# A change to a kernel

A Trainium2 kernel in raw Bass. Each change is traced through the code before it is run; then its result is given, and at the end why.

## The inputs

From the reference program:

~~~python
kernel_name = 'mk_macaron_d1_jaxref_r8_190ac3'
~~~

The reference program's inputs, by name, type and shape:

~~~text
L0_attn_queries: float32 [16, 256, 128]
L0_attn_keys: float32 [1, 512, 128]
L0_attn_values: float32 [1, 512, 128]
L0_attn_Wq_w: float32 [128, 128]
L0_attn_Wq_b: float32 [128]
L0_attn_Wk_w: float32 [128, 128]
L0_attn_Wk_b: float32 [128]
L0_attn_Wv_w: float32 [128, 128]
L0_attn_Wv_b: float32 [128]
L0_ffn_ln_scale: float32 [128]
L0_ffn_ln_bias: float32 [128]
L0_ffn_gate_w: float32 [8, 128]
L0_ffn_Wg: float32 [8, 128, 256]
L0_ffn_Wu: float32 [8, 128, 256]
L0_ffn_Wd: float32 [8, 256, 128]
L0_ffn_sWg: float32 [128, 256]
L0_ffn_sWu: float32 [128, 256]
L0_ffn_sWd: float32 [256, 128]
~~~

## The kernel

This version passes the check below. Parts that the changes do not touch are left out, as marked.

~~~python
from contextlib import ExitStack
import numpy as np
import concourse.bass as bass
from concourse import mybir
F32 = mybir.dt.float32
F32R = mybir.dt.float32r
ALU = mybir.AluOpType
ACT = mybir.ActivationFunctionType
AX = mybir.AxisListType
P = 128
NB, S, H = 16, 256, 128
KEYS, NH, DH = 512, 16, 8
NE, TOPK, INTER = 8, 2, 256
LN_EPS, TOPK_EPS = 1e-5, 1e-5
GT = 4
GTOK = GT * P
NG = NB * S // GTOK
EXP = NE + 1
STEPS = 2 * EXP
KB = KEYS // P
HI, HJ = 4, 4
WCOLS = 2 * INTER + 2 * H
LAG = 3
PRE = 6
RAW = 3
QROWS = 96
LN_VAR = 7
RT, RT_SILU = 27, 7
RING_KINDS = ("S", "PROJ", "YT", "MT")
IN_G, IN_C, IN_K = 4 * 16, 3 * 16, 8 * 16
POOL_SETS = 8
NUM_MOVES, DEN_MOVES = 16 * 8, 16 * 4
def build(nc, d):
    with ExitStack() as ctx:
        def sb(name, shape, dt=F32):
            return ctx.enter_context(nc.sbuf_tensor(name, shape, dt))
        def sem(name):
            return ctx.enter_context(nc.semaphore(name))
        psum = ctx.enter_context(nc.psum_tensor("psum", [P, 8, 512], F32))
# ... lines 40 to 65 left out
        ones = sb("ones", [P, P])
        lower = sb("lower", [P, NE, NE])
        expert_ind = sb("expert_ind", [P, NE])
        expert_sel = sb("expert_sel", [P, NE, P], F32R)
# ... lines 70 to 80 left out
        silu = sb("silu", [P, 2, GTOK])
# ... lines 82 to 91 left out
        bk = sb("bk", [QROWS, HI])
        bv = sb("bv", [P, H])
        head_ind = sb("head_ind", [P, HJ])
        q_stack = sb("q_stack", [P, HI, GTOK], F32R)
        k_parts = q_stack
# ... lines 97 to 101 left out
        k_fp, keysT, valuesT = probs[0:QROWS, 0, :, :], probs[:, 1, 0, :], probs[:, 1, 1, :]
# ... lines 103 to 107 left out
        in_g, in_c, in_k = sem("in_gates"), sem("in_consts"), sem("in_attention")
        in_x = [sem(f"in_x{g}") for g in range(NG)]
        in_w = [sem(f"in_w{r}") for r in range(RAW)]
        gates_scaled, ones_set, pool_set, sel_set = sem("gates_scaled"), sem("ones_set"), sem("pool_set"), sem("sel_set")
# ... lines 112 to 114 left out
        k_ready, k_rounded, k_split, k_stacked = sem("k_ready"), sem("k_rounded"), sem("k_split"), sem("k_stacked")
        wq_rounded, wq_split, v_ready, v_padded, sums_read = (sem("wq_rounded"), sem("wq_split"), sem("v_ready"),
                                                              sem("v_padded"), sem("sums_read"))
# ... lines 118 to 136 left out
        G_BANK, U_BANK, BC_BANK, OUT_BANK, Z_BANK, R_BANK = (0, 1), (2, 3), 4, 5, 6, 7
        S_BANK, ACC_BANK, M_BANK = (0, 2), 4, (6, 7, 5)
        GS_BANK = 5
        def bank(b, rows=P):
            return psum[0:rows, b, :]
        def of_group(buf, g):
            return buf[:, bass.ds(g, 1), :].rearrange("p a n -> p (a n)")
        block = ctx.enter_context(nc.Block())
        def ffn_windows(eng, window, ph):
            window(0, 0, PRE, False)
            if ph == 0:
                window(0, PRE, PRE + STEPS, False)
            with eng.Fori(1 - ph, NG - 1) as g:
                window(g, PRE, PRE + STEPS, False)
            window(NG - 1, PRE, STEPS, True)
        def is_first(g):
            return isinstance(g, int) and g == 0
        def expert_at(k):
            return RAW - 1 if k == 0 else RAW + k // 2 if k % 2 == 1 and k < 2 * (EXP - RAW) else None
        def group_step(g, k):
            return (g + 1, k - STEPS) if k >= STEPS else (g, k)
        AT_STATS, AT_VAR, AT_SHIFT, AT_STATS2, AT_VAR2 = 12, 14, 16, 19, 21
        AT_NORM, AT_COPY, AT_ROUTE_SILU = 16, 19, 28
        AT_RSTD, AT_TURN, AT_SPLIT, AT_RSTD2, AT_LOGITS = 7, 9, 10, 11, 11
        AT_ROUTE, ROUTE_PARTS = 24, 14
        AT_ROUTE_TURN, AT_ROUTE_COPY = 19, 20
        AT_KEYS, AT_VALUES, AT_PARTS = 11, 15, 18
        AT_OUT, AT_OUT_TURN, AT_UPDATE = STEPS + LAG, STEPS + LAG + 1, STEPS + LAG + 2
        AV_LAG = 2
        AT_RECIP, AT_POST = 3, 8
        FIRST, PER_GROUP = HI * KB, HI * KB
        def att_events(k, end):
            dg, r = divmod(k, HI * KB)
            i, kb = divmod(r, KB)
            u = HI * dg + i
            ahead = u + (2 if kb == KB - 1 else 1)
            m = [] if ahead >= HI * end else [("M", ahead, (kb + 1) % GT, j) for j in range(HJ)]
            out = m[:2]
            if dg + 1 < end:
                norm = {0: ("LNS", 0), 1: ("LNS", 1), 2: ("LNS", 2), 3: ("LNS", 3), 5: ("LNN", 0), 6: ("LNN", 1), 7: ("YT", 0), 8: ("YT", 1)}
                out += [(name, dg + 1, part) for name, part in [norm[r]]] if r in norm else []
            if kb == (1 if i == HI - 2 else 0) and u + 2 < HI * end:
                out += [("PROJ", u + 2)]
            out += [("AV", k - AV_LAG)]
# ... lines 181 to 190 left out
        def number(events, start):
            out = []
            for ev in events:
                out.append((*ev, start) if ev[0] in RING_KINDS or ev[0] == "SA" else ev)
                start += ev[0] in RING_KINDS
            return out
        EARLY_USES = 4
# ... lines 198 to 201 left out
        EARLY_MAXIMA = 2 * (STEPS + 2 - 11)
# ... lines 203 to 212 left out
        RING = sum(e[0] in RING_KINDS for e in middle)
# ... lines 214 to 219 left out
        RING_END = sum(e[0] in RING_KINDS for e in final)
        assert RING % 2 == 0
        def ring_uses(events):
            mt, sc = {}, {}
            for ev in opening + (events if events is not opening else []):
                if ev[0] == "MT":
                    mt[ev[1]] = ev[-1]
                if ev[0] == "S" and ev[3] == 1:
                    sc[ev[1] * KB + ev[2]] = ev[-1]
            return mt, sc
        def ring_bank(use):
            if use < EARLY_USES - RING0:
                return (Z_BANK, R_BANK)[(RING0 + use) % 2]
            return S_BANK[(RING0 + use) % 2]
        def m_bank(r, first):
            def of(r):
                if first and r < EARLY_MAXIMA:
                    return M_BANK[r % 2]
                return M_BANK[1 if r % 64 == 63 else r % 64 % 3]
            return of(r), next((q for q in range(r - 1, -1, -1) if of(q) == of(r)), None)
        def att_windows(eng, window):
            window(0, opening)
            with eng.Fori(0, NG - 2) as g:
                window(g, middle)
            window(NG - 2, final)
        def load_expert(eng, e):
            if e >= RAW:
                eng.wait_ge(w_split, e - RAW + 1)
            wg, wu, wd = (d["sWg"], d["sWu"], d["sWd"]) if e == 0 else (d["Wg"][e - 1], d["Wu"][e - 1], d["Wd"][e - 1])
            r = e % RAW
            eng.dma_start(w_raw[:, r, 0:INTER], wg).then_inc(in_w[r], 16)
            eng.dma_start(w_raw[:, r, INTER:2 * INTER], wu).then_inc(in_w[r], 16)
            eng.dma_start(w_raw[:, r, 2 * INTER:].rearrange("p (i n) -> p i n", i=2),
                          wd.rearrange("(i p) n -> p i n", i=2)).then_inc(in_w[r], 16)
        @block.sync
        def _(sp):
            def load_x(g):
                sp.dma_start(x[:, g, :].rearrange("p (b n) -> p b n", b=2),
                             d["x"][2 * g:2 * g + 2].rearrange("b (p t) f -> p b (t f)", t=2)).then_inc(in_x[g], 16)
            def load(to, of, done):
                sp.dma_start(to, d[of]).then_inc(done, 16)
            load_x(0)
            for to, of in ((ident[:], "c_ident"), (gate_t[:], "gate_t"), (ln_scale[:], "ln_scale"), (ln_bias[:], "ln_bias")):
                load(to, of, in_g)
            load(expert_ind[:], "c_expert", in_c)
            load(lower[:].rearrange("p e f -> p (e f)"), "c_lower", in_c)
            load_expert(sp, 1)
            load(head_ind[:], "c_head", in_c)
            load_expert(sp, 2)
            for to, of in ((wk[:].rearrange("p i c -> p (i c)"), "wk"), (keysT, "keysT"), (wvT[:], "wvT"), (valuesT, "valuesT"),
                           (wq_raw.rearrange("p i c -> p (i c)"), "wq"), (bq[:], "bq"), (bk[:], "bk"), (bv[:], "bv")):
                load(to, of, in_k)
            load_x(1)
            for e in range(RAW, EXP):
                load_expert(sp, e)
            for g in range(2, NG):
                load_x(g)
            half = 2 * DH
            def place(g):
                sp.wait_ge(x_attended, g)
                for n, of in ((0, acc_a), (1, acc_b)):
                    sp.wait_ge(acc_copied, 2 * g + (n + 1))
                    for i in range(2):
# ... lines 283 to 291 left out
                for j in range(HJ):
                    sp.dma_start(rden[32 * j:32 * j + 32, :],
                                 d["recip"][:, j, :].unsqueeze(1).broadcast_to([HI, DH, GTOK])).then_inc(rden_placed, 16)
            with sp.Fori(0, NG) as g:
                place(g)
# ... lines 297 to 303 left out
        def _(pe):
            mm = nc.tensor.matmul
            def three(out, w, wl, m, ml, start, stop):
                mm(out, w, m, start=start, stop=False)
                mm(out, w, ml, start=False, stop=False)
                return mm(out, wl, m, start=False, stop=stop)
            def turn(out, in_):
                return nc.tensor.transpose(out, in_, ident[:])
            pe.wait_ge(in_g, IN_G)
            pe.wait_ge(ones_set, 1)
            pe.wait_ge(gates_scaled, 2)
            mm(psum[:, GS_BANK, 0:2 * NE], ones[:], gate_s[:].rearrange("p a e -> p (a e)"),
               start=True, stop=True).then_inc(gates_summed, 1)
            def ffn(ph):
                base, groups = ph * NG * STEPS, ph * NG
                def prep_z(g):
                    pe.wait_ge(ln_done, g + 2 * groups + 1)
                    if not is_first(g):
                        pe.wait_ge(x_updated, g + groups - 1)
                    for t in range(GT):
                        last = turn(psum[:, Z_BANK, t * P:(t + 1) * P], z[:, t, :])
                    last.then_inc(z_turned, 1)
                def prep_logits(g):
                    pe.wait_ge(z_copied, g + groups + 1)
                    pe.wait_ge(route_copied, g + groups)
                    for t in range(GT):
                        last = mm(psum[:, R_BANK, t * NE:(t + 1) * NE], zT[:, t * P:(t + 1) * P], gate_s[:, 0, :],
                                  start=True, stop=True)
                    last.then_inc(logits_ready, 1)
                def turn_route(g):
                    pe.wait_ge(rt_step, g * RT + (groups * RT + RT))
                    for t in range(GT):
                        last = turn(psum[:, R_BANK, t * P:(t + 1) * P], route[:, t, :].bitcast(F32))
                    last.then_inc(route_turned, 1)
                def project_keys(i):
                    pe.wait_ge(in_k, IN_K)
                    if i == 0:
                        pe.wait_ge(z_copied, 2)
                    else:
                        pe.wait_ge(k_ready, 2 * i)
                    mm(bank(Z_BANK, QROWS), wk[:, i, :], keysT, start=True, stop=True).then_inc(k_projected, 1)
                def project_values():
                    pe.wait_ge(k_ready, 2 * HI)
                    for kb in range(KB):
                        last = mm(psum[:, Z_BANK, kb * H:(kb + 1) * H], valuesT[:, kb * P:(kb + 1) * P], wvT[:],
                                  start=True, stop=True)
                    last.then_inc(v_projected, 1)
# ... lines 351 to 369 left out
                def down(g, s):
                    n = g * STEPS + (s + base)
                    e, i = divmod(s, 2)
                    pe.wait_ge(lo_ready, n + 1)
                    if s == 0:
                        pe.wait_ge(out_copied, g + groups)
                    if ph == 1 and is_first(g) and s == 0:
                        pe.wait_ge(acc_copied, 2 * NG)
                    c = 2 * INTER + i * H
                    three(bank(OUT_BANK), w_hi[:, e, c:c + H], w_lo[:, e, c:c + H], h_hi[:, s % LAG, :],
                          h_lo[:, s % LAG, :], s == 0, s == STEPS - 1).then_inc(down_done, 1)
                def broadcast(g, s):
                    e = s // 2 - 1
                    if ph == 0 and e == 0:
                        pe.wait_ge(sel_set, 1)
                    if e == 0:
                        pe.wait_ge(route_copied, g + groups + 1)
                    pe.wait_ge(h_ready, g * (2 * NE) + (groups * 2 * NE + 2 * e))
                    mm(bank(BC_BANK), expert_sel[:, e, :], of_group(route_T, g % 2),
                       start=True, stop=True).then_inc(bc_ready, 1)
                def finish(g, last_group):
                    pe.wait_ge(out_copied, g + groups + 1)
                    if last_group:
                        pe.wait_ge(h_ready, (groups + NG) * 2 * NE)
                    else:
                        pe.wait_ge(z_copied, g + groups + 2)
                    if ph == 0 and is_first(g):
                        pe.wait_ge(v_ready, 1)
                    for t in range(GT):
                        last = turn(psum[:, BC_BANK if last_group else Z_BANK, t * P:(t + 1) * P], out_T[:, t * P:(t + 1) * P])
                    last.then_inc(out_turned, 1)
                def window(g, k0, k1, last):
                    for k in range(k0, k1):
# ... lines 403 to 405 left out
                            down(*group_step(g, k - LAG))
                        if ph == 0 and k == 2:
                            turn_route(g)
                        if s >= 2 and s % 2 == 0:
                            broadcast(gg, s)
                        if not last:
                            if k == AT_TURN:
                                prep_z(g + 1)
                            if k == AT_LOGITS:
                                prep_logits(g + 1)
                            if k == AT_ROUTE_TURN:
                                turn_route(g + 1)
                            if k == AT_OUT_TURN:
                                finish(g, False)
                        if ph == 0 and is_first(g):
                            if AT_KEYS <= k < AT_KEYS + HI:
                                project_keys(k - AT_KEYS)
                            if k == AT_VALUES:
                                project_values()
                        if last and ph == 0:
                            attend(0, beside.get(k, []))
                    if last:
                        for k in range(STEPS, STEPS + LAG):
                            down(g, k - LAG)
                            if ph == 0:
                                attend(0, beside.get(k, []))
                        finish(g, True)
                def run():
                    if ph == 1:
                        pe.wait_ge(s_freed, RING * (NG - 2) + RING0 + RING_END)
                    ffn_windows(pe, window, ph)
                return {"turn": lambda: prep_z(0), "logits": lambda: prep_logits(0), "turn_route": lambda: turn_route(0), "run": run}
            first, second = ffn(0), ffn(1)
            def attend(g0, events):
                mt_use, s_use = ring_uses(events)
                def claim(use):
                    if use >= 2 - RING0:
                        pe.wait_ge(s_freed, g0 * RING + (RING0 + use - 1))
                    return ring_bank(use)
                for ev in events:
                    kind, use = ev[0], ev[-1]
# ... lines 447 to 518 left out
            first["logits"]()
            pe.wait_ge(sums_read, 1)
            first["run"]()
            att_windows(pe, attend)
            second["run"]()
        @block.scalar
        def _(act):
# ... lines 526 to 528 left out
            def round_expert(e):
                act.wait_ge(in_w[e % RAW], 48 * (e // RAW + 1))
                nc.scalar.copy(w_hi[:, e, :], w_raw[:, e % RAW, :]).then_inc(w_rounded, 1)
            def normalise(g, half):
                for t in (2 * half, 2 * half + 1):
                    last = nc.scalar.activation(z[:, t, :], of_group(x, g)[:, t * H:(t + 1) * H], ACT.Identity,
                                                bias=shift[:, t:t + 1], scale=rstd[:, t:t + 1])
                if half == 1:
                    last.then_inc(ln_done, 1)
            def ffn(ph):
                base, groups = ph * NG * STEPS, ph * NG
                def norm(g, half):
                    act.wait_ge(ln_shift, g + (2 * groups + 1))
                    act.wait_ge(z_turned, g + groups)
                    act.wait_ge(ln_var2, g * LN_VAR + groups * LN_VAR)
                    if ph == 1:
                        act.wait_ge(y_added, NG)
                    normalise(g, half)
                def copy_z(g, part):
                    act.wait_ge(z_turned, g + groups + 1)
                    if part == 0:
                        nc.scalar.copy(of_group(zT_hi, g % 2), bank(Z_BANK)).then_inc(z_rounded, 1)
                        return
                    act.wait_ge(z_split, g + groups)
                    act.wait_ge(logits_ready, g + groups)
                    if ph == 1:
                        act.wait_ge(y_split, 2 * NG)
                    nc.scalar.copy(zT[:], bank(Z_BANK)).then_inc(z_copied, 1)
                def route_silu(g, func=ACT.Silu):
                    act.wait_ge(rt_step, g * RT + (groups * RT + RT_SILU))
                    nc.scalar.activation(r_silu[:], r_c[:], func).then_inc(rt_silu, 1)
                def prepare(g, place):
                    if place - AT_NORM in (0, 1):
                        norm(g, place - AT_NORM)
                    if place - AT_COPY in (0, 1):
                        copy_z(g, place - AT_COPY)
                    if place == AT_ROUTE_SILU:
                        route_silu(g)
                def stack_keys(n):
                    if n < HI * HJ:
                        i, j = divmod(n, HJ)
                        nc.scalar.activation(k_stack[:, i, j, :], k_parts[:, i, :].bitcast(F32), ACT.Copy,
                                             scale=head_ind[:, j:j + 1]).then_inc(k_stacked, 1)
                def copy_route(g):
                    act.wait_ge(route_turned, g + groups + 1)
                    nc.scalar.copy(of_group(route_T, g % 2), bank(R_BANK)).then_inc(route_copied, 1)
                def copy_out(g):
                    act.wait_ge(down_done, g * STEPS + (base + STEPS))
                    act.wait_ge(out_turned, g + groups)
                    nc.scalar.copy(out_T[:], bank(OUT_BANK)).then_inc(out_copied, 1)
                def gates(g, s):
                    n = g * STEPS + (s + base)
                    act.wait_ge(gate_ready, n + 1)
                    if not (ph == 0 and is_first(g) and s < 2):
                        act.wait_ge(up_used, n - 1)
                    nc.scalar.activation(silu[:, s % 2, :], bank(G_BANK[s % 2]), ACT.Silu).then_inc(silu_ready, 1)
                def round_h(g, s):
                    n = g * STEPS + (s + base)
                    if s < 2:
                        act.wait_ge(up_used, n + 1)
                    else:
                        act.wait_ge(h_ready, g * (2 * NE) + (groups * 2 * NE + s - 1))
                    if not (ph == 0 and is_first(g) and s < LAG):
                        act.wait_ge(down_done, n - (LAG - 1))
                    nc.scalar.copy(h_hi[:, s % LAG, :], h[:, s % LAG, :]).then_inc(hi_ready, 1)
                def window(g, k0, k1, last):
                    for k in range(k0, k1):
                        if last and ph == 0:
                            attend(0, beside.get(k - 1, []))
                            if k == PRE:
                                act.wait_ge(k_split, HI + 1)
                                act.wait_ge(in_c, IN_C)
                        if k == AT_OUT:
                            copy_out(g)
                        if not last and k == AT_ROUTE_COPY:
                            copy_route(g + 1)
                        gates(*group_step(g, k))
                        if last and ph == 0:
                            stack_keys(2 * (k - PRE))
                        if not last:
                            prepare(g + 1, 2 * k)
                        if ph == 0 and k == 0:
                            route_silu(g)
                        if k >= 1:
                            round_h(*group_step(g, k - 1))
                        if last and ph == 0:
                            stack_keys(2 * (k - PRE) + 1)
                        if ph == 0 and k == 2:
                            copy_route(g)
                        if ph == 0 and is_first(g):
                            if expert_at(k) is not None:
                                round_expert(expert_at(k))
                            if 0 <= k - AT_KEYS - 1 < HI:
                                i = k - AT_KEYS - 1
                                act.wait_ge(in_k, IN_K)
                                act.wait_ge(k_projected, i + 1)
                                act.wait_ge(k_split, 1)
                                nc.scalar.activation(k_fp[:, i, :], bank(Z_BANK, QROWS), ACT.Relu,
                                                     bias=bk[:, i:i + 1]).then_inc(k_ready, 1)
                                nc.scalar.activation(k_parts[0:QROWS, i, :], bank(Z_BANK, QROWS), ACT.Relu,
                                                     bias=bk[:, i:i + 1]).then_inc(k_ready, 1)
                            if k == AT_VALUES + 3:
                                act.wait_ge(v_ready, 1)
                                act.wait_ge(pool_set, POOL_SETS)
                                v_heads = v_fp.rearrange("p k (j i c) -> p k i j c", i=HI, j=HJ)
                                for i in range(HI):
                                    c = DH * (i % 2)
                                    nc.scalar.activation(v_pad[:, :, i, :, c:c + DH], v_heads[:, :, i, :, :],
                                                         ACT.Relu).then_inc(v_padded, 1)
                        if not last:
                            prepare(g + 1, 2 * k + 1)
                    if last:
                        round_h(g, STEPS - 1)
                        copy_out(g)
                def open_norm():
                    for half in range(2):
                        norm(0, half)
                def open_copy():
                    for part in range(2):
                        copy_z(0, part)
                return {"norm": open_norm, "copy": open_copy, "exp": lambda: route_silu(0, ACT.Exp), "copy_route": lambda: copy_route(0), "run": lambda: ffn_windows(act, window, ph)}
            first, second = ffn(0), ffn(1)
            def attend(g0, events):
                for ev in events:
                    kind, use = ev[0], ev[-1]
                    if kind == "NEXT" and ev[1] in second:
                        second[ev[1]]()
                    if kind in RING_KINDS:
                        act.wait_ge(s_filled, g0 * RING + (RING0 + use + 1))
                        b = ring_bank(use)
                    if kind == "LNN":
                        g = g0 + ev[1]
                        if ev[2] == 0:
                            act.wait_ge(ln_shift, g + (NG + 1))
                            act.wait_ge(y_added, g)
                        normalise(g, ev[2])
                    elif kind == "S":
                        _, u, kb, jp, _ = ev
                        k = u * KB + kb
                        if k >= 2 and jp == 0:
                            act.wait_ge(av_done, g0 * 16 + (k - 1))
                        nc.scalar.activation(probs[:, kb % 2, 2 * jp:2 * jp + 2, :], psum[:, b:b + 2, :], ACT.Exp,
                                             scale=float(DH) ** -0.5).then_inc(s_freed, 1)
                    elif kind == "PROJ":
                        u = ev[1]
                        if u >= 2:
                            act.wait_ge(q_ready, g0 * HI + (u - 1))
                        if is_first(g0) and u < HI:
                            act.wait_ge(k_stacked, HJ * (u + 1))
                        nc.scalar.activation(q_stack[0:QROWS, u % HI, :], bank(b, QROWS), ACT.Relu,
                                             bias=bq[:, u % HI:u % HI + 1]).then_inc(q_rounded, 1)
                        nc.scalar.activation(q_fp[:, u % 2, :], psum[0:32, b, :], ACT.Relu,
                                             bias=bq[0:32, u % HI:u % HI + 1]).then_inc(s_freed, 1)
                    elif kind == "YT":
                        _, dg, half, _ = ev
                        act.wait_ge(y_split, g0 * 2 + 2 * dg)
                        cols = slice(2 * half * P, 2 * (half + 1) * P)
                        nc.scalar.copy(yT_hi[:, cols], psum[:, b, 0:2 * P]).then_inc(y_rounded, 1)
                        nc.scalar.copy(zT[:, cols], psum[:, b, 0:2 * P]).then_inc(s_freed, 1)
                    elif kind == "MT":
                        nc.scalar.copy(q_stack[QROWS:P, ev[1] % HI, :], psum[QROWS:P, b, :]).then_inc(s_freed, 1)
                    elif kind == "EVAC":
                        n = ev[1]
                        act.wait_ge(av_done, g0 * 16 + 8 * (n + 1))
                        act.wait_ge(num_placed, g0 * NUM_MOVES + NUM_MOVES * (n // 2))
                        act.wait_ge(den_placed, g0 * DEN_MOVES + DEN_MOVES * (n // 2))
                        nc.scalar.copy(acc_b if n % 2 else acc_a, bank(ACC_BANK)).then_inc(acc_copied, 1)
            first["norm"]()
            round_expert(0)
            first["copy"]()
            round_expert(1)
            first["run"]()
            att_windows(act, attend)
            second["run"]()
        @block.vector
        def _(dve):
            tt, ts = nc.vector.tensor_tensor, nc.vector.tensor_scalar
            stt, cp = nc.vector.scalar_tensor_tensor, nc.vector.tensor_copy
            def spread(v, n):
                return v.unsqueeze(2).broadcast_to([P, GT, n])
            nc.vector.memset(ones[:], 1.0).then_inc(ones_set, 1)
            def moments(rows, stat_sem, tiles=range(GT)):
                for t in tiles:
                    nc.vector.bn_stats(stats[:, t, :], rows[:, t * H:(t + 1) * H]).then_inc(stat_sem, 1)
            def variance_part(n, stat_sem, var_sem, mean_out, part):
                mean_e, mean_o, m2_e, m2_o = (stats[:, :, c] for c in (1, 4, 2, 5))
                total, apart, apart2, m2, var = (ln_tmp[:, c, :] for c in range(5))
                if part == 0:
# ... lines 717 to 720 left out
                    dve.wait_ge(var_sem, n * LN_VAR + 3)
                    ts(mean_out[:], total, 0.5, None, ALU.mult).then_inc(var_sem, 1)
                    stt(out=apart2, in0=apart, scalar=0.25, in1=apart, op0=ALU.mult, op1=ALU.mult).then_inc(var_sem, 1)
                    ts(var, m2, 1.0 / H, LN_EPS, ALU.mult, ALU.add).then_inc(var_sem, 1)
                else:
                    dve.wait_ge(var_sem, n * LN_VAR + 6)
                    tt(var_eps[:], var, apart2, ALU.add).then_inc(var_sem, 1)
            def shift_of(n):
                dve.wait_ge(ln_rstd, n + 1)
                stt(out=shift[:], in0=mean[:], scalar=-1.0, in1=rstd[:], op0=ALU.mult, op1=ALU.mult).then_inc(ln_shift, 1)
            def ffn(ph):
                base, groups = ph * NG * STEPS, ph * NG
                def prep_stats(g, half):
                    if ph == 0 and isinstance(g, int) and half == 0:
                        dve.wait_ge(in_x[g], 16)
                    if ph == 1 and half == 0:
                        dve.wait_ge(x_attended, g + 1)
                    moments(of_group(x, g), ln_stat, (2 * half, 2 * half + 1))
                def prep_var(g, part):
                    variance_part(g + 2 * groups, ln_stat, ln_var, mean, part)
                def prep_shift(g):
                    shift_of(g + 2 * groups)
                def prep_stats2(g, half):
                    dve.wait_ge(ln_done, g + (2 * groups + 1))
                    moments(z[:].rearrange("p t f -> p (t f)"), ln_stat2, (2 * half, 2 * half + 1))
                def prep_var2(g, part):
                    variance_part(g + groups, ln_stat2, ln_var2, mean2, part)
                def prep_route(g, part, by_exp=False):
                    n = g + groups
                    def done(ins):
                        ins.then_inc(rt_step, 1)
                    def after(step):
                        dve.wait_ge(rt_step, n * RT + step)
# ... lines 754 to 832 left out
                def prepare(g, place):
                    if place - AT_STATS in (0, 1):
                        prep_stats(g, place - AT_STATS)
                    if place - AT_VAR in (0, 1):
                        prep_var(g, place - AT_VAR)
                    if place == AT_SHIFT:
                        prep_shift(g)
                    if place - AT_STATS2 in (0, 1):
                        prep_stats2(g, place - AT_STATS2)
                    if place - AT_VAR2 in (0, 1):
                        prep_var2(g, place - AT_VAR2)
                    if 0 <= place - AT_ROUTE < ROUTE_PARTS:
                        prep_route(g, place - AT_ROUTE)
                def product(g, s, between):
                    n = g * STEPS + (s + base)
                    dve.wait_ge(up_ready, n + 1)
                    dve.wait_ge(silu_ready, n + 1)
                    if not (ph == 0 and is_first(g) and s < LAG):
                        dve.wait_ge(lo_ready, n - (LAG - 1))
                    if s < 2:
                        tt(h[:, s % LAG, :], silu[:, s % 2, :], bank(U_BANK[s % 2]), ALU.mult).then_inc(up_used, 1)
                        between()
                    else:
                        dve.wait_ge(h_ready, g * (2 * NE) + (groups * 2 * NE + s - 2))
                        tt(act_up[:], silu[:, s % 2, :], bank(U_BANK[s % 2]), ALU.mult).then_inc(up_used, 1)
                        between()
                        dve.wait_ge(bc_ready, g * NE + (groups * NE + s // 2))
                        dve.wait_ge(up_used, n + 1)
                        tt(h[:, s % LAG, :], act_up[:], bank(BC_BANK), ALU.mult).then_inc(h_ready, 1)
                def update(g, last_group):
                    dve.wait_ge(out_turned, g + groups + 1)
                    stt(out=of_group(x, g), in0=bank(BC_BANK if last_group else Z_BANK), scalar=0.5, in1=of_group(x, g),
                        op0=ALU.mult, op1=ALU.add).then_inc(x_updated, 1)
                def window(g, k0, k1, last):
                    for k in range(k0, k1):
                        if last and ph == 0:
                            attend(0, beside.get(k - 1, []))
                        def between():
                            if not last:
                                prepare(g + 1, 2 * k)
                        product(*group_step(g, k), between)
                        if not last:
                            prepare(g + 1, 2 * k + 1)
                        if ph == 0 and k < 2:
                            for part in range(4 + 5 * k, 9 + 5 * k):
                                prep_route(g, part)
                        if ph == 0 and is_first(g):
                            if expert_at(k) is not None:
                                split_expert(expert_at(k))
                            if k == AT_VALUES + 2:
                                add_bias()
                            if 0 <= k - AT_PARTS < HI:
                                split_keys(k - AT_PARTS)
                            if k == AT_PARTS + HI:
                                split_queries()
                            if k == PRE + STEPS - 1:
                                for x_g in range(2, NG):
                                    dve.wait_ge(in_x[x_g], 16)
                        if ph == 1 and k == 2:
                            reciprocals(NG - 1)
                        if not last:
                            if k == AT_UPDATE:
                                update(g, False)
                    if last:
                        if ph == 0:
                            for k in range(STEPS - 1, STEPS + LAG):
                                attend(0, beside.get(k, []))
                        update(g, True)
                def open_route():
                    for part in range(ROUTE_PARTS if ph == 1 else 4):
                        prep_route(0, part, ph == 1)
                def open_stats():
                    for part in range(2):
                        prep_stats(0, part)
                    for part in range(2):
                        prep_var(0, part)
                def open_stats2():
                    for part in range(2):
                        prep_stats2(0, part)
                    for part in range(2):
                        prep_var2(0, part)
                return {"stats": open_stats, "norm": lambda: prep_shift(0), "stats2": open_stats2, "route": open_route, "run": lambda: ffn_windows(dve, window, ph)}
            first, second = ffn(0), ffn(1)
            def split_expert(e):
                dve.wait_ge(w_rounded, e + 1)
                tt(w_lo[:, e, :], w_raw[:, e % RAW, :], w_hi[:, e, :].bitcast(F32), ALU.subtract).then_inc(w_split, 1)
            def split_keys(i):
                dve.wait_ge(k_ready, 2 * i + 2)
                tt(k_parts[32:64, i, :], k_fp[32:64, i, :], k_parts[32:64, i, :].bitcast(F32), ALU.subtract).then_inc(k_split, 1)
            def add_bias():
                dve.wait_ge(in_k, IN_K)
                dve.wait_ge(v_projected, 1)
                tt(v_fp, bank(Z_BANK).rearrange("p (k c) -> p k c", k=KB), bv[:].unsqueeze(1).broadcast_to([P, KB, H]),
                   ALU.add).then_inc(v_ready, 1)
            def split_queries():
                cp(wq_hi[:], wq_raw).then_inc(wq_rounded, 1)
                dve.wait_ge(wq_rounded, 1)
                tt(wq_lo[:], wq_raw, wq_hi[:].bitcast(F32), ALU.subtract).then_inc(wq_split, 1)
            def reciprocals(g):
                dve.wait_ge(den_placed, g * DEN_MOVES + DEN_MOVES)
                nc.vector.reciprocal(den_c[:], den_c[:]).then_inc(recip_done, 1)
            first["stats"]()
            dve.wait_ge(in_g, IN_G)
            ts(gate_s[:, 0, :], gate_t[:], ln_scale[:], None, ALU.mult).then_inc(gates_scaled, 1)
            ts(gate_s[:, 1, :], gate_t[:], ln_bias[:], None, ALU.mult).then_inc(gates_scaled, 1)
            first["norm"]()
            split_expert(0)
            dve.wait_ge(gates_summed, 1)
            cp(gate_sum[:].rearrange("p a e -> p (a e)"), psum[:, GS_BANK, 0:2 * NE]).then_inc(sums_read, 1)
            first["stats2"]()
            dve.wait_ge(in_c, IN_C)
            for e in range(NE):
                last = ts(expert_sel[:, e, :], ones[:], expert_ind[:, e:e + 1], None, ALU.mult)
            last.then_inc(sel_set, 1)
            dve.wait_ge(sums_read, 1)
            first["route"]()
            split_expert(1)
            def attend(g0, events):
                mt_use, _ = ring_uses(events)
                for ev in events:
                    kind = ev[0]
                    if kind == "NEXT" and ev[1] in second:
                        second[ev[1]]()
                    if kind == "M":
                        _, u, qt, j = ev
                        r = 16 * u + 4 * qt + j
                        dve.wait_ge(m_filled, g0 * 64 + (r + 1))
                        b, _ = m_bank(r, is_first(g0))
                        nc.vector.tensor_reduce(neg_max[:, u % 2, qt, j:j + 1], bank(b), AX.X, ALU.max,
                                                negate=True).then_inc(m_freed, 1)
                        if qt == GT - 1 and j == HJ - 1:
                            dve.wait_ge(m_freed, g0 * 64 + 16 * (u + 1))
                            if u >= 1:
                                dve.wait_ge(s_filled, g0 * RING + (RING0 + mt_use[u - 1] + 1))
                            cp(max_stage[:, :, QROWS:QROWS + HJ], neg_max[:, u % 2]).then_inc(max_hi, 1)
                            dve.wait_ge(max_hi, g0 * HI + (u + 1))
                            tt(max_stage[:, :, QROWS + HJ:QROWS + 2 * HJ], neg_max[:, u % 2],
                               max_stage[:, :, QROWS:QROWS + HJ].bitcast(F32), ALU.subtract).then_inc(max_lo, 1)
                    elif kind == "LNS":
                        _, dg, part = ev
                        if part < 2:
                            moments(of_group(x, g0 + dg), ln_stat, (2 * part, 2 * part + 1))
                        else:
                            variance_part(g0 + (dg + NG), ln_stat, ln_var, mean, part - 2)
                    elif kind == "LNN" and ev[2] == 0:
                        shift_of(g0 + (ev[1] + NG))
                    elif kind == "RECIP":
                        reciprocals(g0 + ev[1])
# ... lines 981 to 984 left out
        def _(pool):
            nc.gpsimd.memset(minus_half[:], -0.5).then_inc(pool_set, 1)
            nc.gpsimd.memset(route[:].bitcast(F32), 0.0).then_inc(pool_set, 1)
            nc.gpsimd.memset(max_stage[:].bitcast(F32), 0.0).then_inc(pool_set, 1)
            nc.gpsimd.memset(v_pad[:], 0.0).then_inc(pool_set, 1)
            pool.wait_ge(pool_set, 4)
            for i in range(HI):
                c = 2 * DH + DH * (i % 2)
                nc.gpsimd.memset(v_pad[:, :, i, :, c:c + DH], 1.0).then_inc(pool_set, 1)
            pool.wait_ge(pool_set, POOL_SETS)
            def inverse_root(n, var_sem, out, out_sem):
                pool.wait_ge(var_sem, n * LN_VAR + LN_VAR)
                nc.gpsimd.tensor_tensor(out[:], var_eps[:], minus_half[:], ALU.pow).then_inc(out_sem, 1)
            def ffn(ph):
                base, groups = ph * NG * STEPS, ph * NG
                def prep_stats(g):
                    inverse_root(g + 2 * groups, ln_var, rstd, ln_rstd)
                def prep_norm(g):
                    inverse_root(g + groups, ln_var2, rstd2, ln_rstd2)
                def prep_split(g):
                    pool.wait_ge(z_rounded, g + groups + 1)
                    pool.wait_ge(z_copied, g + groups + 1)
                    nc.gpsimd.tensor_tensor(of_group(zT_lo, g % 2), zT[:], of_group(zT_hi, g % 2).bitcast(F32),
                                            ALU.subtract).then_inc(z_split, 1)
                def split_h(g, s):
                    n = g * STEPS + (s + base)
                    pool.wait_ge(hi_ready, n + 1)
                    nc.gpsimd.tensor_tensor(h_lo[:, s % LAG, :], h[:, s % LAG, :], h_hi[:, s % LAG, :].bitcast(F32),
                                            ALU.subtract).then_inc(lo_ready, 1)
                def window(g, k0, k1, last):
                    for k in range(k0, k1):
                        if last and ph == 0:
                            attend(0, beside.get(k - 1, []))
                        if k >= 1:
                            split_h(*group_step(g, k - 1))
                        if not last:
                            if k == AT_RSTD:
                                prep_stats(g + 1)
                            if k == AT_SPLIT:
                                prep_split(g + 1)
                            if k == AT_RSTD2:
                                prep_norm(g + 1)
                        if ph == 1 and k == PRE - 1:
                            post(NG - 1)
                    if last:
                        split_h(g, STEPS - 1)
                return {"stats": lambda: prep_stats(0), "stats2": lambda: prep_norm(0), "split": lambda: prep_split(0),
                        "run": lambda: ffn_windows(pool, window, ph)}
            first, second = ffn(0), ffn(1)
            def attend(g0, events):
                for ev in events:
                    kind, use = ev[0], ev[-1]
                    if kind == "NEXT" and ev[1] in second:
                        second[ev[1]]()
                    if kind == "POST":
                        post(g0 + ev[1])
                    elif kind == "LNS" and ev[2] == 3:
                        inverse_root(g0 + (ev[1] + NG), ln_var, rstd, ln_rstd)
                    elif kind == "PROJ":
                        u = ev[1]
                        i = u % HI
                        pool.wait_ge(s_freed, g0 * RING + (RING0 + use + 1))
                        pool.wait_ge(q_rounded, g0 * HI + (u + 1))
                        nc.gpsimd.tensor_tensor(q_stack[0:32, i, :], q_fp[:, u % 2, :],
                                                q_stack[0:32, i, :].bitcast(F32), ALU.subtract).then_inc(q_ready, 1)
                    elif kind == "YT":
                        g, half = g0 + ev[1], ev[2]
                        cols = slice(2 * half * P, 2 * (half + 1) * P)
                        pool.wait_ge(s_freed, g0 * RING + (RING0 + use + 1))
                        pool.wait_ge(y_rounded, 2 * g + (half + 1))
                        nc.gpsimd.tensor_tensor(yT_lo[:, cols], zT[:, cols], yT_hi[:, cols].bitcast(F32),
                                                ALU.subtract).then_inc(y_split, 1)
                        if half == 1:
                            nc.gpsimd.tensor_tensor(of_group(x, g), of_group(x, g), z[:].rearrange("p t f -> p (t f)"),
                                                    ALU.add).then_inc(y_added, 1)
            def post(g):
                pool.wait_ge(rden_placed, g * (16 * HJ) + 16 * HJ)
                pool.wait_ge(num_placed, g * NUM_MOVES + NUM_MOVES)
                nc.gpsimd.tensor_tensor(num, num, rden, ALU.mult).then_inc(att_done, 1)
                pool.wait_ge(att_done, g + 1)
                pool.wait_ge(y_added, g + 1)
                for t in range(2):
                    xs = of_group(x, g).rearrange("p (b k t) -> p b k t", b=2, t=2)[:, :, :, t]
                    last = nc.gpsimd.tensor_tensor(xs, xs, num.rearrange("p (b t k) -> p b t k", b=2, t=2)[:, :, t, :], ALU.add)
                last.then_inc(x_attended, 1)
            first["stats"]()
            first["stats2"]()
            first["split"]()
            nc.gpsimd.memset(k_parts[:].bitcast(F32), 1.0).then_inc(k_split, 1)
            first["run"]()
            att_windows(pool, attend)
            second["run"]()
def kernel(L0_attn_queries, L0_attn_keys, L0_attn_values, L0_attn_Wq_w, L0_attn_Wq_b, L0_attn_Wk_w, L0_attn_Wk_b,
           L0_attn_Wv_w, L0_attn_Wv_b, L0_ffn_ln_scale, L0_ffn_ln_bias, L0_ffn_gate_w, L0_ffn_Wg, L0_ffn_Wu, L0_ffn_Wd,
           L0_ffn_sWg, L0_ffn_sWu, L0_ffn_sWd):
    import concourse.bacc as bacc
    from concourse.bass_utils import run_bass_kernel_spmd
    f32 = np.float32
    def arr(a):
        return np.ascontiguousarray(np.asarray(a))
    def stack_weights(w):
        w = arr(w).T.reshape(H, HJ, HI, DH).transpose(0, 2, 1, 3).reshape(H, HI, 1, HJ * DH)
        return np.ascontiguousarray(np.repeat(w, 3, axis=2).reshape(H, HI * QROWS))
    def stack_bias(b):
        b = arr(b).reshape(HJ, HI, DH).transpose(0, 2, 1).reshape(HJ * DH, HI)
        return np.ascontiguousarray(np.tile(b, (3, 1)))
    p = np.arange(P)
    copies = p[:, None] < QROWS
    head = np.where(copies, (p[:, None] % 32) // DH == np.arange(HJ), (p[:, None] - QROWS) % HJ == np.arange(HJ))
    head = head & (p[:, None] < QROWS + 2 * HJ)
    expert = (p[:, None] == np.arange(NE)) | (p[:, None] == 32 + np.arange(NE))
    lower = np.arange(NE)[None, :] < np.arange(NE)[:, None]
    arrays = {
# ... lines 1098 to 1100 left out
        "bv": np.ascontiguousarray(np.tile(arr(L0_attn_Wv_b)[None, :], (P, 1))),
# ... lines 1102 to 1108 left out
    d = {n: nc.dram_tensor(f"in_{n}", a.shape, mybir.dt.from_np(a.dtype), kind="ExternalInput").ap() for n, a in arrays.items()}
    d["out"] = nc.dram_tensor("out_x", (NB, S, H), F32, kind="ExternalOutput").ap()
    d["recip"] = nc.dram_tensor("recip", (HI, HJ, GTOK), F32).ap()
# ... lines 1112 to 1115 left out
~~~

## The check

Each version is built for the chip and then run in the instruction-level simulator with its race detector on. The run must end, and the outputs must be finite and agree with the reference within bounds. A version can fail by a data race, a semaphore race, a deadlock, NaN or inf, wrong values, a read of memory that it has not written, or a refusal by the build. The simulator fills memory that was never written with NaN and refuses most reads of bytes that still belong to an earlier tile. The race detector takes semaphore waits and drains, with what follows from them, as order. Queue order serves between TensorE's matmuls and transposes, except in the row-tile case below; on another engine it does not order a compute instruction's write after an earlier compute instruction's read, whatever the distance. It also counts as data races, when nothing orders them, two engines on one PSUM bank and 32-partition quadrant, reads included; two matmuls from different row tiles of one tiling mode into one bank and quadrant; and two Pool instructions in which different Q7 cores both read or both write the same 16 partitions, the cores being counted from each operand's start partition. A wait on an engine's compute instruction covers its earlier compute instructions. Most reads of SBUF or PSUM bytes last written under another tensor's name are refused, padding included.

## Change 1, to the kernel above

~~~diff
--- before.py
+++ after.py
@@ -160,7 +160,7 @@
         AT_RSTD, AT_TURN, AT_SPLIT, AT_RSTD2, AT_LOGITS = 7, 9, 10, 11, 11
         AT_ROUTE, ROUTE_PARTS = 24, 14
         AT_ROUTE_TURN, AT_ROUTE_COPY = 19, 20
-        AT_KEYS, AT_VALUES, AT_PARTS = 11, 15, 18
+        AT_KEYS, AT_VALUES, AT_PARTS = 11, 20, 18
         AT_OUT, AT_OUT_TURN, AT_UPDATE = STEPS + LAG, STEPS + LAG + 1, STEPS + LAG + 2
         AV_LAG = 2
         AT_RECIP, AT_POST = 3, 8
@@ -263,8 +263,8 @@
                 load(to, of, in_g)
             load(expert_ind[:], "c_expert", in_c)
             load(lower[:].rearrange("p e f -> p (e f)"), "c_lower", in_c)
+            load(head_ind[:], "c_head", in_c)
             load_expert(sp, 1)
-            load(head_ind[:], "c_head", in_c)
             load_expert(sp, 2)
             for to, of in ((wk[:].rearrange("p i c -> p (i c)"), "wk"), (keysT, "keysT"), (wvT[:], "wvT"), (valuesT, "valuesT"),
                            (wq_raw.rearrange("p i c -> p (i c)"), "wq"), (bq[:], "bq"), (bk[:], "bk"), (bv[:], "bv")):
@@ -418,8 +418,8 @@
                             if k == AT_OUT_TURN:
                                 finish(g, False)
                         if ph == 0 and is_first(g):
-                            if AT_KEYS <= k < AT_KEYS + HI:
-                                project_keys(k - AT_KEYS)
+                            if k in range(AT_KEYS, AT_KEYS + 2 * HI, 2):
+                                project_keys((k - AT_KEYS) // 2)
                             if k == AT_VALUES:
                                 project_values()
                         if last and ph == 0:
@@ -607,8 +607,6 @@
                             stack_keys(2 * (k - PRE))
                         if not last:
                             prepare(g + 1, 2 * k)
-                        if ph == 0 and k == 0:
-                            route_silu(g)
                         if k >= 1:
                             round_h(*group_step(g, k - 1))
                         if last and ph == 0:
@@ -618,15 +616,13 @@
                         if ph == 0 and is_first(g):
                             if expert_at(k) is not None:
                                 round_expert(expert_at(k))
-                            if 0 <= k - AT_KEYS - 1 < HI:
-                                i = k - AT_KEYS - 1
+                            if 0 <= k - AT_KEYS - 1 < 2 * HI:
+                                i, part = divmod(k - AT_KEYS - 1, 2)
                                 act.wait_ge(in_k, IN_K)
                                 act.wait_ge(k_projected, i + 1)
                                 act.wait_ge(k_split, 1)
-                                nc.scalar.activation(k_fp[:, i, :], bank(Z_BANK, QROWS), ACT.Relu,
-                                                     bias=bk[:, i:i + 1]).then_inc(k_ready, 1)
-                                nc.scalar.activation(k_parts[0:QROWS, i, :], bank(Z_BANK, QROWS), ACT.Relu,
-                                                     bias=bk[:, i:i + 1]).then_inc(k_ready, 1)
+                                nc.scalar.activation(k_parts[0:QROWS, i, :] if part else k_fp[:, i, :], bank(Z_BANK, QROWS),
+                                                     ACT.Relu, bias=bk[:, i:i + 1]).then_inc(k_ready, 1)
                             if k == AT_VALUES + 3:
                                 act.wait_ge(v_ready, 1)
                                 act.wait_ge(pool_set, POOL_SETS)
@@ -646,7 +642,7 @@
                 def open_copy():
                     for part in range(2):
                         copy_z(0, part)
-                return {"norm": open_norm, "copy": open_copy, "exp": lambda: route_silu(0, ACT.Exp), "copy_route": lambda: copy_route(0), "run": lambda: ffn_windows(act, window, ph)}
+                return {"norm": open_norm, "copy": open_copy, "silu": lambda: route_silu(0), "exp": lambda: route_silu(0, ACT.Exp), "copy_route": lambda: copy_route(0), "run": lambda: ffn_windows(act, window, ph)}
             first, second = ffn(0), ffn(1)
             def attend(g0, events):
                 for ev in events:
@@ -696,6 +692,7 @@
             first["norm"]()
             round_expert(0)
             first["copy"]()
+            first["silu"]()
             round_expert(1)
             first["run"]()
             att_windows(act, attend)
@@ -873,13 +870,10 @@
                         product(*group_step(g, k), between)
                         if not last:
                             prepare(g + 1, 2 * k + 1)
-                        if ph == 0 and k < 2:
-                            for part in range(4 + 5 * k, 9 + 5 * k):
-                                prep_route(g, part)
                         if ph == 0 and is_first(g):
                             if expert_at(k) is not None:
                                 split_expert(expert_at(k))
-                            if k == AT_VALUES + 2:
+                            if k == AT_VALUES + 1:
                                 add_bias()
                             if 0 <= k - AT_PARTS < HI:
                                 split_keys(k - AT_PARTS)
@@ -899,7 +893,7 @@
                                 attend(0, beside.get(k, []))
                         update(g, True)
                 def open_route():
-                    for part in range(ROUTE_PARTS if ph == 1 else 4):
+                    for part in range(ROUTE_PARTS):
                         prep_route(0, part, ph == 1)
                 def open_stats():
                     for part in range(2):
@@ -940,13 +934,10 @@
             dve.wait_ge(gates_summed, 1)
             cp(gate_sum[:].rearrange("p a e -> p (a e)"), psum[:, GS_BANK, 0:2 * NE]).then_inc(sums_read, 1)
             first["stats2"]()
+            split_expert(1)
+            dve.wait_ge(sums_read, 1)
             dve.wait_ge(in_c, IN_C)
-            for e in range(NE):
-                last = ts(expert_sel[:, e, :], ones[:], expert_ind[:, e:e + 1], None, ALU.mult)
-            last.then_inc(sel_set, 1)
-            dve.wait_ge(sums_read, 1)
             first["route"]()
-            split_expert(1)
             def attend(g0, events):
                 mt_use, _ = ring_uses(events)
                 for ev in events:
@@ -1068,6 +1059,10 @@
                     last = nc.gpsimd.tensor_tensor(xs, xs, num.rearrange("p (b t k) -> p b t k", b=2, t=2)[:, :, t, :], ALU.add)
                 last.then_inc(x_attended, 1)
             first["stats"]()
+            pool.wait_ge(in_c, IN_C)
+            pool.wait_ge(ones_set, 1)
+            nc.gpsimd.tensor_tensor(expert_sel[:], expert_ind[:].unsqueeze(2).broadcast_to([P, NE, P]),
+                                    ones[:].unsqueeze(1).broadcast_to([P, NE, P]), ALU.mult).then_inc(sel_set, 1)
             first["stats2"]()
             first["split"]()
             nc.gpsimd.memset(k_parts[:].bitcast(F32), 1.0).then_inc(k_split, 1)
~~~

### Trace

1. The hunks in order:
 - `AT_VALUES` goes from 15 to 20 (Z bank, `v_projected`).
 - `in_c` load order: `head_ind` now precedes `load_expert(sp, 1)`.
 - PE: `project_keys` runs at k = 11, 13, 15, 17.
 - ACT: `route_silu(g)` leaves the window at k == 0.
 - ACT: the key Relus are split over k = 12..19, one per step.
 - ACT: a new "silu" entry, called after `first["copy"]()`.
 - DVE: route parts 4..13 leave the window; `add_bias` goes to k = 21; `open_route` runs all 14 parts.
 - DVE: the `expert_sel` loop is removed; `split_expert(1)` comes before `first["route"]()`.
 - Pool: one `tensor_tensor` writes `expert_sel` and increments `sel_set`.

2. Window scope. `ffn_windows` for ph 0 calls window(0, 0, 6), window(0, 6, 24), a Fori from 1, then the last. STEPS = 18, so k runs to 23 for g = 0. `k == 0` and `k < 2` occur only in the first call, where g = 0. Removing those lines therefore touches group 0 only, and the new opening calls must stand in for them once each.

3. Route chain of group 0. Do DVE and ACT now wait on each other in the opening? Part 4 or later presumably waits `rt_silu`; `prep_route` is left out. ACT's `route_silu(0)` waits `rt_step >= RT_SILU` = 7. ACT order is norm, `round_expert(0)`, copy, silu, `round_expert(1)`. DVE order is stats, gates, norm, `split_expert(0)`, gate_sum, stats2, `split_expert(1)`, route. `split_expert(1)` waits `w_rounded >= 2`, which is ACT's `round_expert(1)`, queued after `first["silu"]`. The silu waits `rt_step >= 7`, which only DVE's `prep_route` produces; `done(ins)` increments `rt_step` inside `prep_route`, reached from `first["route"]()`, queued after `split_expert(1)`.

4. Is that cycle real? With n = 0, `act.wait_ge(rt_step, g * RT + (groups * RT + RT_SILU))` is 0 + 0 + 7. The first 7 increments of `rt_step` for group 0 must precede. Before the route on DVE come `moments`, `variance_part`, `shift_of`, the gates, `split_expert(0)` and the gate_sum copy; these increment `ln_stat`, `ln_var`, `ln_shift`, `gates_scaled`, `w_split` and `sums_read`, and stats2 gives `ln_stat2` and `ln_var2`. None is `rt_step`. The other `prep_route` calls on DVE are in `prepare` (windows, later) and formerly at k < 2. Could another engine increment `rt_step`? The printed ACT silu increments `rt_silu`; the printed Pool code has no `rt_step`. The left-out Pool lines do not include any (Pool is printed in full). PE's left-out parts run matmuls into PSUM, and PE waits on `rt_step`.

5. Is `w_rounded >= 2` reachable otherwise? `round_expert` is `nc.scalar.copy(w_hi[:, e, :], ...).then_inc(w_rounded, 1)`. Before the silu only `round_expert(0)` has run: `w_rounded` = 1. `split_expert(1)` waits `w_rounded, e + 1` = 2. The next `round_expert(1)` stands behind the silu. A wait on an engine's stream holds the instructions behind it, so ACT stops at 7 on `rt_step` (value 0) and DVE stops at 2 on `w_rounded` (value 1).

6. Do both engines arrive at these waits? ACT: norm needs `ln_shift` 1, which DVE gives in `first["norm"]`. The copy needs `z_turned` 1 (PE, after `ln_done`). The second part needs `z_split >= 0` and `logits_ready >= 0`. So ACT gets to the silu. DVE: `split_expert(0)` needs `w_rounded` 1, given before the copy. `gates_summed` comes from PE. stats2 waits `ln_done` 1. DVE then meets `split_expert(1)`. Both block for good, whatever the timing.

7. In the old order, DVE ran parts 0..3 before `split_expert(1)`, and ACT ran `round_expert(1)` before the silu in the window, so neither waited on the other in this way. The diff moves both sides into the crossing order.

8. `expert_sel` on Pool: `expert_ind` is [P, NE] broadcast over P, and `ones` is [P, P] broadcast over NE; both shapes are [128, 8, 128] and the output is F32R SBUF. Pool waits `in_c >= 48` and `ones_set`. IN_C = 48 needs all three `in_c` loads, and `head_ind` now comes earlier in the queue. PE's first `broadcast` waits `sel_set` 1. Pool touches no PSUM here. That closes.

9. Keys: PE at 11 + 2i waits `k_ready >= 2i`, and ACT writes `k_fp` at 12 + 2i and `k_parts` at 13 + 2i. PE's project 1 at k = 13 needs both Relus of i = 0; the second is issued in ACT's k = 13 block, which does not wait for PE work of the same step beyond what earlier steps supply, apart from the left-out gate and up order. `split_keys(i)` at k = 18 + i waits 2i + 2; i = 3 at k = 21 comes after ACT's k = 19. PE's values at k = 20 wait `k_ready` 8. `add_bias` at 21 precedes the Z-bank reader `finish` at k = 22, which waits `v_ready`. `v_pad` at k = 23 is the last window step. These hold on the printed lines; PE order inside a step is partly left out.

10. Weighing. The riskiest remaining spot is the Z bank, with group 1's z turned at k = 9 and copied at about k = 9 and 10, before the keys' `z_copied >= 2` wait. It is never reached, since the opening stops first. ACT waits on `rt_step` for DVE's route, and DVE waits on `w_rounded` for the copy queued behind ACT's wait. Both waits are printed, certain on every schedule, and have no other producer. The forecast is a deadlock before the first FFN window's work completes.

Verdict before the run: it deadlocks (chance of passing: 3 in 100).

### Result

The version deadlocked.

~~~text
DeadlockException: Deadlock detected!
simulate(): machine quiescent with 24 timeline(s) still parked — deadlock:
  core 0 I-217: parked on SemWait { wait: SyncWait { sync_type: semaphore, id: 120, ant_name: Some("w_split"), wait_mode: sem_ge_imm, wait_value: Some(2), wait_reg: None }, receive_overhead_ns: 12 }
  core 0 I-3097: parked on SemWait { wait: SyncWait { sync_type: semaphore, id: 146, ant_name: Some("rt_step"), wait_mode: sem_ge_imm, wait_value: Some(7), wait_reg: None }, receive_overhead_ns: 8 }
  core 0 I-4695: parked on SemWait { wait: SyncWait { sync_type: semaphore, id: 119, ant_name: Some("w_rounded"), wait_mode: sem_ge_imm, wait_value: Some(2), wait_reg: None }, receive_overhead_ns: 7 }
  core 0 I-6978: parked on SemWait { wait: SyncWait { sync_type: semaphore, id: 157, ant_name: Some("hi_ready"), wait_mode: sem_ge_imm, wait_value: Some(1), wait_reg: None }, receive_overhead_ns: 35 }
[cut]
~~~

## Trying a fix

Steps 3 to 6 hold: ACT is I-3097 on `rt_step` 7, DVE I-4695 on `w_rounded` 2. The rest of the message is cut. A repair must break the crossing; placing `round_expert(1)` before `first["silu"]()` does so and keeps the new DVE order.

~~~diff
--- before.py
+++ after.py
@@ -693,6 +693,6 @@
             round_expert(0)
             first["copy"]()
+            round_expert(1)
             first["silu"]()
-            round_expert(1)
             first["run"]()
             att_windows(act, attend)
~~~

`round_expert(1)` now needs only `in_w[1]` at 48 and the z copies, none of which waits for the route, so `split_expert(1)` passes and the route can raise `rt_step` to 7. Risks the deadlock hid: the key and value projections in the Z bank at k = 11 to 23, the one Pool write of `expert_sel`, and a left-out alias of `v_fp`. The printed waits order the first two, so a pass is likely. Chance of passing: 83 in 100.

The patched version passed the check.

The pass confirms that `round_expert(1)` needs nothing from the route; no chip ran the patched version. The patch cures the fault and gives up only the silu's place ahead of that rounding. Moving `split_expert(1)` behind `first["route"]()` on DVE would also break this crossing, though no run tried it. The forecast's "k = 11 to 23" is too wide: the projections run at k = 11 to 20, and `add_bias` reads at 21. The alias of `v_fp` was a guess at left-out lines.

## Why change 1 failed

The deciding rule comes from the waits in the code: each engine's stream runs in order, so an increment queued behind a wait cannot help to meet that wait. Before the change ACT rounded expert 1 ahead of the silu, which sat in the window. A chip would hang too: the Trainium skill's page "Debugging Trainium Hangs" names an unsatisfiable set of semaphore waits as a cause.

The trace in hindsight. Steps 3 to 6 decided it.

Step 9 is false in "the Z-bank reader `finish`": `finish` writes that bank, by `turn(psum[:, BC_BANK if last_group else Z_BANK, ...], out_T[...])`. The other counts there (k = 21, 22, 23) recount correctly.

Step 3's "presumably" and step 4's view of PE's unprinted lines were guesses, and step 9 leaned on partly left-out order. The deadlock bears out step 4: nothing else raised `rt_step` to 7. The patched version's pass settles steps 8 and 9 for the simulator: `expert_sel` on Pool, the split key Relus and the moved values all stand in it, though no run tested them alone. Step 3's guess about part 4 is shown by neither run, and the deadlock does not need it.

To carry over. When calls are moved on in-order engines, write out the new orders side by side. For each wait, find the increments that meet it and the waits queued ahead of them, and check that this chain, followed across the engines, never comes back to the first wait.
